# A change to a kernel

A Trainium2 kernel in raw Bass. Each change is traced through the code before it is run; then its result is given, and at the end why.

## The inputs

The reference program's inputs, by name, type and shape:

~~~text
x: float32 [32, 112, 320]
ctx_2048: float32 [32, 375, 512]
fside_S_0: float32 [112]
L0_xattn_Wq: float32 [320, 320]
L0_xattn_Wk: float32 [320, 512]
L0_xattn_Wv: float32 [320, 512]
L0_xattn_Wk_ip: float32 [320, 512]
L0_xattn_Wv_ip: float32 [320, 512]
L0_xattn_Wo: float32 [320, 320]
L0_xattn_bo: float32 [320]
L1_xattn_W_q: float32 [320, 320]
L1_xattn_W_k: float32 [512, 320]
L1_xattn_W_v: float32 [512, 320]
L1_xattn_W_k_ip: float32 [512, 320]
L1_xattn_W_v_ip: float32 [512, 320]
L1_xattn_W_out: float32 [320, 320]
L1_xattn_b_out: float32 [320]
~~~

## The kernel

This version passes the check below. Parts that the changes do not touch are left out, as marked.

~~~python
from contextlib import ExitStack
import concourse.bass as bass
from concourse import mybir
from concourse.alu_op_type import AluOpType as ALU
B, S, C, T, E = 32, 112, 320, 375, 512
H, D = 20, 16
TEXT0, TEXT1, NIP = 77, 371, 4
# ... lines 8 to 17 stand in the diff
HALVES = [(0, 12), (12, 20)]
MT = [(0, 0), (128, 0), (192, 64)]
NI = B * NIP
GO = [0, T - NIP, T - NIP + 243]
TEXT_TILE = 3
class Order:
    def __init__(self):
        self.stages, self.nth, self.many = [], {}, {}
        self.ring, self.slot, self.freed = {}, {}, {}
    def add(self, kind, *key):
        self.many[kind] = self.many.get(kind, 0) + 1
        self.nth[kind, key] = self.many[kind]
        self.stages.append((kind, key))
    def at(self, kind, *key):
        return self.nth[kind, key]
    def share(self, buffer, slots, what, signal, value):
        ends = self.ring.setdefault(buffer, [])
        self.slot[buffer, what] = len(ends) % slots
        self.freed[buffer, what] = ends[len(ends) - slots] if len(ends) >= slots else None
        ends.append((signal, value))
def stage_order():
    o = Order()
    later = []
    tile, uses = [0], [0]
    def in_bank(what, signal, value):
        o.share("R", 3, what, signal, value)
    def flush():
        now = later[:]
# ... lines 46 to 53 stand in the diff
        o.share("rem", 2, ("k", b, l, m), "k_low", o.at("k", b, l, m))
    def queries(b, l):
        o.add("q", b, l)
        in_bank(("q", b, l), "q_rem", o.at("q", b, l))
# ... lines 58 to 72 stand in the diff
        def next_tokens():
            if done[0] < len(vs):
# ... lines 75 to 77 left out
        yield
        for b, l, t in todo:
            if l is None:
# ... lines 81 to 97 stand in the diff
        todo = ((n, 0, 0), (b, 1, 0), (b, None, 0), (b, 1, 1), (b, None, 1), (b, 1, 2), (b, None, 2), (n, 0, 1), (n, 0, 2))
        tail = values([x for x in todo if x[0] < B])
        if n < B:
# ... lines 101 to 127 left out
    def scores(b, l, g):
        n = uses[0]
# ... lines 130 to 146 stand in the diff
            n = scores(b, 1, g) if g < NG else None
            if g:
                o.add("y", b, g - 1, prev)
                for j in range(3):
                    in_bank(("y", prev, j), "w_times_y", 3 * (o.many["y"] - 1) + j + 1)
            between(g, False)
# ... lines 153 to 167 stand in the diff
        o.add("o_mm", b, 0)
        in_bank(("o_mm", b, 0), "x_added", o.at("o_mm", b, 0))
        yield
        o.add("x1_T", b)
        in_bank(("x1_T", b), "x1_T_copied", o.at("x1_T", b))
        yield
# ... lines 174 to 179 stand in the diff
        in_bank(("ns_T", b), "ns_sum", o.at("ns_T", b))
        yield
# ... lines 182 to 307 left out
class Waiter:
    def __init__(self, engine):
        self.engine, self.passed = engine, {}
    def wait_ge(self, sem, value):
        if self.passed.get(sem.name, 0) < value:
            self.passed[sem.name] = value
            self.engine.wait_ge(sem, value)
class Steps:
    def __init__(self):
        self.n = 0
    def one(self):
# ... lines 319 to 325 stand in the diff
        def sb(name, shape, dt=fp32):
            return ctx.enter_context(nc.sbuf_tensor(name, shape, dt))
        def pb(name, shape, dt=fp32):
            return ctx.enter_context(nc.psum_tensor(name, shape, dt))
        def sem(name):
            return ctx.enter_context(nc.semaphore(name))
# ... lines 332 to 343 left out
        Qs = [sb(f"Qs{i}", [102, H, S], bf16) for i in range(2)]
        kst = [sb(f"kst{i}", [128, 3, T], bf16) for i in range(2)]
# ... lines 346 to 362 stand in the diff
        xT = sb("xT", [128, 3, 128])
        x1 = [sb(f"x1_{i}", [S, C]) for i in range(2)]
# ... lines 365 to 372 stand in the diff
        mrem = sb("mrem", [2 * H, S])
        ms = sb("ms", [2 * H, 3, S], bf16)
        sip = [sb(f"sip{i}", [S, H, NIP]) for i in range(2)]
        num = sb("num", [S, H, NIP])
        zs = sb("zs", [S, H])
# ... lines 378 to 387 left out
        ident = sb("ident_sb", [128, 128])
        sel = sb("sel_sb", [128, NG, 32])
        mip = sb("mip_sb", [128, 1])
# ... lines 391 to 399 left out
        ST = pb("ST", [128, 3, 512])
        PN = pb("PN", [128, 2, 512])
        PV, NS = PN[:, 0, :], PN[:, 1, :]
        R = [pb(f"R{i}", [128, 512]) for i in range(3)]
# ... lines 404 to 418 stand in the diff
            sem(n) for n in ("d_bound", "d_root", "fused", "fus_less", "ip_exp", "ip_weights", "ip_T", "ip_T_copied",
                             "ip_mm", "ip_added", "num_read"))
        o_T, o_T_copied, o_mm, x_added, x1_T, x1_T_copied = (
            sem(n) for n in ("o_T", "o_T_copied", "o_mm", "x_added", "x1_T", "x1_T_copied"))
        kip_mm, kip_hi, kip_rem, kip_mid, kip_low = (sem(n) for n in ("kip_mm", "kip_hi", "kip_rem", "kip_mid", "kip_low"))
        vip_mm, vip_copied, nip_mm, nip_max, nip_root, csq_made, ones_set, vbd_made = (
            sem(n) for n in ("vip_mm", "vip_copied", "nip_mm", "nip_max", "nip_root", "csq_made", "ones_set", "vbd_made"))
# ... lines 426 to 436 stand in the diff
        d_kr = [[sem(f"d_kr{l}{i}") for i in range(2)] for l in range(2)]
        d_qw = [sem(f"d_qw{i}") for i in range(2)]
        d_qr = [sem(f"d_qr{i}") for i in range(2)]
        d_m = [sem(f"d_m{i}") for i in range(2)]
        d_vw, d_v = sem("d_vw"), sem("d_v")
# ... lines 442 to 445 left out
        at, slot = o.at, o.slot
# ... lines 447 to 454 left out
        for (kind, key), n in o.nth.items():
# ... lines 456 to 458 left out
        for (kind, key), n in o.nth.items():
            if kind == "v_mm" and key[2] != TEXT_TILE:
                user_of_parts[key[3]] = n
        def free(w, buffer, what):
            if o.freed[buffer, what]:
                signal, value = o.freed[buffer, what]
                w.wait_ge(freed_by[signal], value)
        def parts_ready(j, b, l, t):
            return (parts_dve, at("parts_dve", b, l, t)) if ("parts_dve", (b, l, t)) in o.nth else (
# ... lines 468 to 485 stand in the diff
        def tensor(e):
            w = Waiter(e)
            for kind, key in o.stages:
# ... lines 489 to 491 left out
                elif kind == "k":
                    b, l, m = key
                    c0 = 256 if l is None else 128 * m
# ... lines 495 to 503 left out
                    else:
                        w.wait_ge(d_load["wk0"], 16)
                        for k in range(4):
                            e.matmul(r[:, 0:128], wk[0][:, k, c0:c0 + 128], c[:, k, 0:128], start=k == 0, stop=k == 3,
                                     skip_group_check=True)
                        w.wait_ge(d_load["wkip0"], 16)
                        for k in range(3):
                            e.matmul(r[:, TEXT0:T], wk[1][:, k, c0:c0 + 128], c[:, k, TEXT0:T], start=k == 0, stop=False,
                                     skip_group_check=True)
                        e.matmul(r[:, TEXT0:T], wk[1][:, 3, c0:c0 + 128], c[:, 3, TEXT0:T], start=False, stop=True,
                                 skip_group_check=True).then_inc(k_mm, 1)
# ... lines 515 to 585 left out
                elif kind == "s_max":
                    b, l, h0, wide = key
                    n, to = (3, ST) if wide else (2, PN)
# ... lines 589 to 606 left out
                elif kind == "scores":
# ... lines 608 to 611 left out
                    for u in range(3):
                        for h in range(GH):
                            if u < 2 or h < GH - 1:
                                e.matmul(ST[:, u, S * h:S * h + S], Ks[l][0:m, GH * g + h, 128 * u:128 * u + 128],
                                         Qs[l][0:m, GH * g + h, :], start=True, stop=True)
                    h = GH * g + GH - 1
                    e.matmul(ST[:, 2, S * GH - S:S * GH], Ks[l][0:m, h, 256:384], Qs[l][0:m, h, :], start=True,
# ... lines 619 to 645 stand in the diff
                    w.wait_ge(p_round, at("p_round", n))
                    for j in range(3):
                        free(w, "R", ("y", n, j))
                        r, nj = R[slot["R", ("y", n, j)]], ROWS[j]
                        for u in range(j + 1):
# ... lines 651 to 653 left out
                            if u < j:
                                e.matmul(r[0:nj, 0:QW], Gl[0:ROWS[u], q:q + nj], pr[0:ROWS[u], QW * u:QW * u + QW],
                                         start=False, stop=False)
                        e.matmul(r[0:nj, 0:QW], Gl[0:nj, GO[j]:GO[j] + nj], pr[0:nj, QW * j:QW * j + QW], start=False,
# ... lines 658 to 681 stand in the diff
                        free(w, "NS", ("ns", b))
                    for j in range(3):
                        w.wait_ge(w_times_y, 3 * (NG * b + g) + j + 1)
                        e.matmul(NS[32 * j:32 * j + 32, 0:QW], sel[0:ROWS[j], g, :],
                                 w2[n % 2][0:ROWS[j], QW * j:QW * j + QW], start=g == 0, stop=g == NG - 1,
                                 skip_group_check=True).then_inc(ns_mm, 1)
                elif kind == "o_T":
                    b, l = key
# ... lines 690 to 696 stand in the diff
                        e.transpose(r[0:128, S * k:S * k + S], o_sum[:, 128 * k:128 * k + 128], ident[0:S, 0:S])
                    e.transpose(r[0:64, 2 * S:3 * S], o_sum[:, 256:320], ident[0:S, 0:S]).then_inc(o_T, 1)
# ... lines 699 to 729 left out
                elif kind == "ip_mm":
                    b, = key
                    free(w, "R", ("ip_mm", b))
                    w.wait_ge(ip_T_copied, b + 1)
                    w.wait_ge(vbd_made, b + 1)
# ... lines 735 to 741 stand in the diff
                return e.scalar_tensor_tensor(out=to, in0=x, scalar=s, in1=y, op0=op0, op1=op1)
            def parts_sum(to, x):
                return e.tensor_reduce(to, x, X, ALU.add)
# ... lines 745 to 750 stand in the diff
                    j, n = nk[key], TEXT1 if l == 1 else T
                    i = slot["rem", ("k",) + key]
# ... lines 753 to 770 left out
                elif kind == "image_values":
# ... lines 772 to 776 left out
                    e.tensor_scalar(nv, R[slot["R", "image_norms"]][:, 0:NI], EPS2, None, ALU.max).then_inc(nip_max, 1)
                    w.wait_ge(nip_root, 1)
                    e.reciprocal(nv, nv).then_inc(dve_step, own.one())
                    w.wait_ge(dve_step, own.n)
                    e.tensor_scalar(nv, nv, 0.5, None, ALU.mult).then_inc(dve_step, own.one())
                    w.wait_ge(dve_step, own.n)
# ... lines 783 to 789 stand in the diff
                    w.wait_ge(wv_hi, at("weights", l))
                    tt(wvl[l][:], raw, wvh[l][:].bitcast(fp32), ALU.subtract).then_inc(wv_low, 1)
# ... lines 792 to 794 left out
                elif kind == "parts":
                    b, l, t, j, who = key
                    if who == "dve":
# ... lines 798 to 801 left out
                        if j >= 2:
                            w.wait_ge(v_mm, user_of_parts[j - 2])
# ... lines 804 to 816 stand in the diff
                    ps = R[slot["R", ("g", b, t)]][0:n, 128 * t:T]
                    w.wait_ge(g_hi, at("g", b, t))
# ... lines 819 to 822 left out
                elif kind == "q":
                    b, l = key
                    ps = R[slot["R", ("q",) + key]][:, 0:384].rearrange("p (m q) -> p m q", m=3)[:, :, 0:S]
# ... lines 826 to 832 left out
                elif kind == "s_max":
                    b, l, h0, wide = key
                    n, to = (3, ST) if wide else (2, PN)
# ... lines 836 to 841 left out
                    else:
# ... lines 843 to 845 left out
                        e.tensor_copy(sip[b % 2][:, h0:h0 + n, :], to[0:S, 0:n, TEXT1:T]).then_inc(s_max_read, 1)
                elif kind == "m_neg":
                    b, l = key
                    n, m_ = (2 * H, m0) if l == 0 else (H, m1)
                    i = at("m_neg", b, l)
# ... lines 851 to 865 stand in the diff
                    w.wait_ge(p_round, k)
                    if k > 2:
                        w.wait_ge(ns_mm, 3 * (k - 2))
                    if k > NG:
                        w.wait_ge(ns_T, (k - 1) // NG)
                    stt(w2[n % 2][:], p32[n % 2][:], 2.0, pr[:].bitcast(fp32), ALU.mult, ALU.subtract).then_inc(w_made, 1)
                elif kind == "y":
                    b, g, n = key
                    k = at("p_round", n)
                    for j in range(3):
                        nj = ROWS[j]
                        w.wait_ge(y_mm, 3 * (k - 1) + j + 1)
# ... lines 878 to 920 stand in the diff
                    w.wait_ge(o_mm, at("o_mm", b, l))
                    if l == 0:
# ... lines 923 to 925 left out
                        tt(x_[:], r[0:S, 0:C], xn[:], ALU.add).then_inc(x_added, 1)
                    else:
                        w.wait_ge(x1_T, b + 1)
                        tt(x_[:], r[0:S, 0:C], x_[:], ALU.add).then_inc(x_added, 1)
# ... lines 930 to 936 stand in the diff
                        "p (h j g) -> p g h j", j=3, g=32)[:, 0:NG]).then_inc(ns_sum, 1)
                    w.wait_ge(ns_sum, b + 1)
                    w.wait_ge(dve_step, own.n)
                    stt(d2[:].rearrange("p (g h) -> p g h", h=GH), zq[:].rearrange("p (g h) -> p g h", h=GH), EPS2 / 2,
                        by_g, ALU.mult, ALU.max).then_inc(d_bound, 1)
# ... lines 942 to 974 left out
        def scalar(e):
            w = Waiter(e)
            def copy(to, x, scale=1.0):
                return e.activation(to, x, ACT.Copy, scale=scale)
            for kind, key in o.stages:
# ... lines 980 to 1020 left out
                elif kind == "parts":
                    b, l, t, j, who = key
                    if who == "pool":
                        n = 119 if t == 2 else 128
                        w.wait_ge(d_ctx[b % 2], 16 * (b // 2 + 1))
                        if j >= 2:
                            w.wait_ge(v_mm, user_of_parts[j - 2])
                        copy(ch[j % 2][:, :, 0:n], cT[b % 2][:, :, 128 * t:128 * t + n]).then_inc(c_hi, 1)
                elif kind == "v":
                    b, l, t = key
# ... lines 1031 to 1052 stand in the diff
                    ps = R[slot["R", ("g", b, t)]][0:n, 128 * t:T]
# ... lines 1054 to 1076 stand in the diff
                    i = at("q", b, l)
                    w.wait_ge(q_mm, i)
                    if i > 1:
                        w.wait_ge(d_qw[q_before[key][1]], 48 * (q_before[key][0] + 1))
                    copy(qst[:, :, 0, :], ps, 0.25).then_inc(q_hi, 1)
                elif kind == "m_T":
# ... lines 1083 to 1089 left out
                    copy(ms[0:n, 0, :], r[0:n, 0:S]).then_inc(m_hi, 1)
                elif kind == "scores":
                    b, l, g, n = key
                    i = n % 2
# ... lines 1094 to 1106 stand in the diff
                    if k > 1:
                        w.wait_ge(y_mm, 3 * (k - 1))
                        w.wait_ge(w_made, k - 1)
                    e.activation(pr[:].rearrange("p (u q) -> p u q", u=3), ST[:, :, 0:QW], ACT.Exp).then_inc(p_round, 1)
# ... lines 1111 to 1150 left out
        def gpsimd(e):
            w, own = Waiter(e), Steps()
            def less(to, x, y):
                return e.tensor_tensor(to, x, y, ALU.subtract)
            for kind, key in o.stages:
                if kind == "start":
# ... lines 1157 to 1168 stand in the diff
                    w.wait_ge(d_load["small"], 48)
# ... lines 1170 to 1184 left out
                elif kind == "parts":
                    b, l, t, j, who = key
                    if who == "pool":
                        n = 119 if t == 2 else 128
# ... lines 1189 to 1215 stand in the diff
                    less(qst[:, :, 2, :], qrem[:], qst[:, :, 1, :]).then_inc(q_low, 1)
                elif kind == "m_split":
# ... lines 1218 to 1220 left out
                    less(mrem[0:n, :], mrem[0:n, :], ms[0:n, 0, :]).then_inc(pool_step, own.one())
                    w.wait_ge(pool_step, own.n)
# ... lines 1223 to 1235 stand in the diff
                    e.tensor_tensor(vbd[:], vbd[:], bmask[:], ALU.mult).then_inc(vbd_made, 1)
        def sync(e):
# ... lines 1238 to 1245 left out
            for kind, key in o.stages:
# ... lines 1247 to 1293 left out
                elif kind == "k":
                    b, l, m = key
                    j, c0 = nk[key], 256 if l is None else 128 * m
# ... lines 1297 to 1303 left out
                elif kind == "k_stack":
                    b, l, part = key
                    h0, h1 = HALVES[part]
# ... lines 1307 to 1350 left out
        pv_nth, s_nth, l_of, ready_nth, q_before, m_before = {}, {}, {}, {}, {}, {}
        firsts, rounds, q_last, m_last = 0, 0, None, None
        for kind, key in o.stages:
# ... lines 1354 to 1397 left out
    mip = np.ones((128, 1), np.float32)
# ... lines 1399 to 1427 left out
~~~

## The check

Each version is built for the chip and then run in the instruction-level simulator with its race detector on. The run must end, and the outputs must be finite and agree with the reference within bounds. A version can fail by a data race, a semaphore race, a deadlock, NaN or inf, wrong values, a read of memory that it has not written, or a refusal by the build. The simulator fills memory that was never written with NaN and refuses most reads of bytes that still belong to an earlier tile.

## Change 1, to the kernel above

~~~diff
--- before.py
+++ after.py
@@ -8,10 +8,10 @@
 KW = 384
 GH, NG = 4, 5
 QW = GH * S
-PADQ = 128 - S
+FV0, FV1 = D + 1, D + 1 + NIP
 ROWS = [128, 128, 115]
+PV_PARTS = [((0, 1), (2, 3), (4,)), ((0, 1, 2, 3), (4,))]
 EPS2 = 1e-24
-LOG_P = 8.317766166719343
 QPART = [0, 1, 2, 0, 1, 0]
 KPART = [0, 0, 0, 1, 1, 2]
 CT = [(0, 128), (128, 128), (256, 64)]
@@ -46,8 +46,6 @@
         later.clear()
         for stage in now:
             o.add(*stage)
-            if stage[0] == "g4_split":
-                later.append(("w4",) + stage[1:])
     def keys(b, l, m):
         o.add("k", b, l, m)
         in_bank(("k", b, l, m), "k_rem", o.at("k", b, l, m))
@@ -58,15 +56,11 @@
     def tokens(j, b, l, t, who):
         o.add("parts", b, l, t, j, who)
         o.add("parts_" + who, b, l, t)
-    def value_split(b, l, t):
-        o.add("v", b, l, t)
-        o.share("rem", 2, ("v", b, l, t), "v_low", o.at("v", b, l, t))
-        later.append(("v_rest", b, l, t))
     def text_values(b):
         o.add("v_mm", b, 0, TEXT_TILE, tile[0])
-        in_bank(("v", b, 0, TEXT_TILE), "v_whole", o.at("v_mm", b, 0, TEXT_TILE, tile[0]))
+        in_bank(("v", b, 0, TEXT_TILE), "v_copied", o.at("v_mm", b, 0, TEXT_TILE, tile[0]))
         flush()
-        value_split(b, 0, TEXT_TILE)
+        o.add("v", b, 0, TEXT_TILE)
     def values(todo):
         vs = [x for x in todo if x[1] is not None]
         done = [0]
@@ -81,17 +75,17 @@
                 o.add("g", b, t)
                 in_bank(("g", b, t), "g_lo", o.at("g", b, t))
                 if t == 2:
-                    later.append(("g4_split", b))
+                    later.append(("w4", b))
                 if t == 2 and b + 2 < B:
                     o.add("ctx", b + 2, "act")
             else:
                 j = tile[0]
                 tile[0] += 1
                 o.add("v_mm", b, l, t, j)
-                in_bank(("v", b, l, t), "v_whole", o.at("v_mm", b, l, t, j))
+                in_bank(("v", b, l, t), "v_copied", o.at("v_mm", b, l, t, j))
                 next_tokens()
                 flush()
-                value_split(b, l, t)
+                o.add("v", b, l, t)
             yield
     def ahead(b):
         n = b + 1
@@ -130,17 +124,22 @@
         uses[0] += 1
         o.add("scores", b, l, g, n)
         if l == 0:
-            o.share("ST", 1, ("scores", n), "p_hi", n + 1)
+            o.share("ST", 1, ("scores", n), "p_whole", n + 1)
         return n
     def groups0(b, between):
         prev = None
         for g in range(NG + 1):
             n = scores(b, 0, g) if g < NG else None
             between(g)
+            if g in (3, 5):
+                turn(b, 0, g // 2 - 1)
             if g:
                 o.add("pv0", b, g - 1, prev)
-                o.share("PV", 1, ("pv", prev), "pv_read", o.many.get("pv0", 0) + o.many.get("pv1", 0))
+                o.share("PV", 1, ("pv", prev), "pv_read", prev + 1)
             prev = n
+    def turn(b, l, part):
+        o.add("pvT", b, l, part)
+        in_bank(("pvT", b, l, part), "pvT_read", o.at("pvT", b, l, part))
     def groups1(b, between):
         prev = None
         for g in range(NG + 1):
@@ -153,15 +152,19 @@
             if n is not None:
                 o.add("p_round", n)
                 o.share("ST", 1, ("scores", n), "p_round", o.at("p_round", n))
+            if g == 5:
+                turn(b, 1, 0)
             if g:
                 o.add("pv1", b, g - 1, prev)
-                o.share("PV", 1, ("pv", prev), "pv_read", o.many.get("pv0", 0) + o.many.get("pv1", 0))
+                o.share("PV", 1, ("pv", prev), "pv_read", prev + 1)
                 o.add("ns", b, g - 1, prev)
                 if g == 1:
                     o.share("NS", 1, ("ns", b), "ns_read", b + 1)
             between(g, True)
             prev = n
     def finish0(b):
+        turn(b, 0, 2)
+        yield
         o.add("o_T", b, 0)
         in_bank(("o_T", b, 0), "o_T_copied", o.at("o_T", b, 0))
         yield
@@ -174,6 +177,7 @@
         queries(b, 1)
     def finish1(b):
         o.add("v_ip", b)
+        turn(b, 1, 1)
         o.add("ns_copy", b)
         yield
         o.add("ns_T", b)
@@ -319,7 +323,7 @@
         self.n += 1
         return 1
 def xattn_two_layers(nc, a, out):
-    fp32, f32r, bf16, fp16 = mybir.dt.float32, mybir.dt.float32r, mybir.dt.bfloat16, mybir.dt.float16
+    fp32, f32r, bf16 = mybir.dt.float32, mybir.dt.float32r, mybir.dt.bfloat16
     ACT, X = mybir.ActivationFunctionType, mybir.AxisListType.X
     ctx = ExitStack()
     with ctx:
@@ -346,17 +350,14 @@
         rem = [sb(f"rem{i}", [128, T]) for i in range(2)]
         qst = sb("qst", [128, 3, 3, S], bf16)
         qrem = sb("qrem", [128, 3, S])
-        V0t = sb("V0t", [TEXT0, H, 49], bf16)
-        V0 = sb("V0", [128, 3, H, 49], bf16)
-        V1 = sb("V1", [128, 3, H, 61], bf16)
+        V0t = sb("V0t", [TEXT0, H, FV0])
+        V0 = sb("V0", [128, 3, H, FV0])
+        V1 = sb("V1", [128, 3, H, FV1])
         g4 = sb("g4", [128, 3, NIP])
-        g4r = sb("g4r", [128, 3, NIP])
-        g4s = sb("g4s", [128, 3, 3, NIP], bf16)
         Gh = sb("Gh", [128, 729], f32r)
         Gl = sb("Gl", [128, 729], f32r)
         p32 = [sb(f"p32_{i}", [128, 3 * QW]) for i in range(2)]
-        ph = [sb(f"ph_{i}", [128, 3 * QW + PADQ], fp16) for i in range(2)]
-        pl = [sb(f"pl_{i}", [128, 3 * QW + PADQ], fp16) for i in range(2)]
+        pvt = [sb("pvt0", [128, NG, 2 * S]), sb("pvt1", [128, NG, S])]
         pr = sb("pr", [128, 3 * QW], f32r)
         w2 = [sb(f"w2_{i}", [128, 3 * QW]) for i in range(2)]
         xn = sb("xn", [S, C])
@@ -365,8 +366,8 @@
         x1T = sb("x1T", [128, 3, 128])
         oT = x1T[:, :, 0:S]
         o_sum = sb("o", [S, C])
-        acc = [sb(f"acc{i}", [S, 2 * GH, D]) for i in range(2)]
-        rz = sb("rz", [S, 2 * GH])
+        acc = sb("acc", [S, 4 * GH, D])
+        rz = sb("rz", [S, 4 * GH])
         m0 = sb("m0", [S, 2 * H])
         m1 = sb("m1", [S, H])
         mn = sb("mn", [S, 2 * H])
@@ -404,15 +405,13 @@
         k_mm, k_hi, k_rem, k_mid, k_mid_act, k_low, k_ready = (
             sem(n) for n in ("k_mm", "k_hi", "k_rem", "k_mid", "k_mid_act", "k_low", "k_ready"))
         q_mm, q_hi, q_rem, q_mid, q_low = (sem(n) for n in ("q_mm", "q_hi", "q_rem", "q_mid", "q_low"))
-        v_mm, v_whole, v_sub, v_sub_dve, v_mid, v_low = (
-            sem(n) for n in ("v_mm", "v_whole", "v_sub", "v_sub_dve", "v_mid", "v_low"))
+        v_mm, v_copied = (sem(n) for n in ("v_mm", "v_copied"))
         c_hi, parts_dve, parts_pool = (sem(n) for n in ("c_hi", "parts_dve", "parts_pool"))
-        g_mm, g_hi, g_lo, g4_hi, g4_low, w4_copied = (sem(n) for n in ("g_mm", "g_hi", "g_lo", "g4_hi", "g4_low", "w4_copied"))
+        g_mm, g_hi, g_lo, w4_copied = (sem(n) for n in ("g_mm", "g_hi", "g_lo", "w4_copied"))
         s_max_mm, s_max_read, m_neg, m_T, m_hi, m_low = (
             sem(n) for n in ("s_max_mm", "s_max_read", "m_neg", "m_T", "m_hi", "m_low"))
-        s_mm, p_whole, p_hi, p_low, p_low_first, p_round, w_made = (
-            sem(n) for n in ("s_mm", "p_whole", "p_hi", "p_low", "p_low_first", "p_round", "w_made"))
-        pv_mm, pv_read, o_added = (sem(n) for n in ("pv_mm", "pv_read", "o_added"))
+        s_mm, p_whole, p_round, w_made = (sem(n) for n in ("s_mm", "p_whole", "p_round", "w_made"))
+        pv_mm, pv_read, pvT, pvT_read, o_added = (sem(n) for n in ("pv_mm", "pv_read", "pvT", "pvT_read", "o_added"))
         y_mm, w_times_y, ns_mm, ns_read, ns_T, ns_sum = (
             sem(n) for n in ("y_mm", "w_times_y", "ns_mm", "ns_read", "ns_T", "ns_sum"))
         d_bound, d_root, fused, fus_less, ip_exp, ip_weights, ip_T, ip_T_copied, ip_mm, ip_added, num_read = (
@@ -426,11 +425,11 @@
         pads_set, pool_set, oT_ones, v_mask, wv_hi, wv_low = (
             sem(n) for n in ("pads_set", "pool_set", "oT_ones", "v_mask", "wv_hi", "wv_low"))
         act_step, dve_step, pool_step = (sem(n) for n in ("act_step", "dve_step", "pool_step"))
-        freed_by = {"k_rem": k_rem, "k_low": k_low, "q_rem": q_rem, "v_whole": v_whole, "v_low": v_low, "g_lo": g_lo,
+        freed_by = {"k_rem": k_rem, "k_low": k_low, "q_rem": q_rem, "v_copied": v_copied, "g_lo": g_lo,
                     "m_hi": m_hi, "w_times_y": w_times_y, "o_T_copied": o_T_copied, "x_added": x_added,
                     "x1_T_copied": x1_T_copied, "ns_sum": ns_sum, "ip_T_copied": ip_T_copied, "ip_added": ip_added,
                     "kip_rem": kip_rem, "vip_copied": vip_copied, "nip_max": nip_max, "s_max_read": s_max_read,
-                    "p_hi": p_hi, "p_round": p_round, "pv_read": pv_read, "ns_read": ns_read}
+                    "p_whole": p_whole, "p_round": p_round, "pv_read": pv_read, "pvT_read": pvT_read, "ns_read": ns_read}
         d_ctx = [sem(f"d_ctx{i}") for i in range(2)]
         d_x, d_xn = sem("d_x"), sem("d_xn")
         d_kw = [[sem(f"d_kw{l}{i}") for i in range(2)] for l in range(2)]
@@ -468,18 +467,11 @@
                 parts_pool, at("parts_pool", b, l, t))
         def rows(name):
             return a[name].rearrange("(k e) c -> e k c", e=128)
-        def early(l, t):
-            return l == 0 and t in (0, TEXT_TILE)
         def v_place(l, t):
             if t == TEXT_TILE:
                 return V0t, TEXT0
             n = (119 if l == 0 else 115) if t == 2 else 128
             return (V0 if l == 0 else V1)[0:n, t], n
-        early_nth, late_nth = {}, {}
-        for kind, key in o.stages:
-            if kind == "v":
-                which = early_nth if early(*key[1:]) else late_nth
-                which[key] = len(which) + 1
         k_odd = {}
         for key, j in nk.items():
             k_odd[key] = sum(1 for i in nk.values() if i <= j and i % 2 == j % 2)
@@ -619,27 +611,33 @@
                              stop=True).then_inc(s_mm, 1)
                 elif kind == "pv0":
                     b, g, n = key
-                    i = n % 2
-                    w.wait_ge(v_low, at("v", b, 0, 2))
-                    w.wait_ge(p_hi, n + 1)
-                    w.wait_ge(p_low, n + 1)
-                    w.wait_ge(p_low_first, l_of[n][1])
+                    p = p32[n % 2]
+                    w.wait_ge(v_copied, at("v", b, 0, 2))
+                    w.wait_ge(p_whole, n + 1)
                     free(w, "PV", ("pv", n))
-                    for h in range(GH):
-                        hh = GH * g + h
-                        for c in range(2):
-                            for u in ((0,) if c == 0 else (0, 1, 2)):
-                                k = TEXT0 if c == 0 else 119 if u == 2 else 128
-                                v = V0t[0:k, hh, :] if c == 0 else V0[0:k, u, hh, :]
-                                q0, v0 = QW * u + S * h, 98 * h + 49 * c
-                                e.matmul(PV[:, v0:v0 + 49], ph[i][0:k, q0:q0 + 128], v, start=h == 0 and c == 0,
-                                         stop=False, skip_group_check=True)
-                                if h < GH - 1 or c == 0 or u < 2:
-                                    e.matmul(PV[:, v0:v0 + 49], pl[i][0:k, q0:q0 + 128], v, start=False, stop=False,
-                                             skip_group_check=True)
-                    q0, v0 = QW * 2 + S * (GH - 1), 98 * (GH - 1) + 49
-                    e.matmul(PV[:, v0:v0 + 49], pl[i][0:119, q0:q0 + 128], V0[0:119, 2, GH * g + GH - 1, :], start=False,
-                             stop=True, skip_group_check=True).then_inc(pv_mm, 1)
+                    for u in range(-1, 3):
+                        k = TEXT0 if u < 0 else 119 if u == 2 else 128
+                        for h in range(GH):
+                            hh, q0 = GH * g + h, QW * max(u, 0) + S * h
+                            v, c = (V0t[0:k, hh, :], 0) if u < 0 else (V0[0:k, u, hh, :], S)
+                            if u < 2 or h < GH - 1:
+                                e.matmul(PV[32 * h:32 * h + FV0, c:c + S], v, p[0:k, q0:q0 + S], start=u < 0, stop=u == 2,
+                                         skip_group_check=True)
+                    h = GH - 1
+                    e.matmul(PV[32 * h:32 * h + FV0, S:2 * S], V0[0:119, 2, GH * g + h, :],
+                             p[0:119, 2 * QW + S * h:2 * QW + S * h + S], start=False, stop=True,
+                             skip_group_check=True).then_inc(pv_mm, 1)
+                elif kind == "pvT":
+                    b, l, part = key
+                    r = R[slot["R", ("pvT",) + key]]
+                    free(w, "R", ("pvT",) + key)
+                    groups = PV_PARTS[l][part]
+                    w.wait_ge(pv_read, s_nth[b, l, groups[-1]])
+                    blocks = [(g, S * c) for g in groups for c in range(2 - l)]
+                    for i, (g, c) in enumerate(blocks[:-1]):
+                        e.transpose(r[0:S, 128 * i:128 * i + 128], pvt[l][:, g, c:c + S], ident[:])
+                    i, (g, c) = len(blocks) - 1, blocks[-1]
+                    e.transpose(r[0:S, 128 * i:128 * i + 128], pvt[l][:, g, c:c + S], ident[:]).then_inc(pvT, 1)
                 elif kind == "y":
                     b, g, n = key
                     w.wait_ge(g_lo, at("g", b, 2))
@@ -658,24 +656,21 @@
                                  stop=True).then_inc(y_mm, 1)
                 elif kind == "pv1":
                     b, g, n = key
-                    i = n % 2
-                    w.wait_ge(v_low, at("v", b, 1, 2))
-                    w.wait_ge(w4_copied, 3 * (b + 1))
-                    w.wait_ge(p_hi, n + 1)
-                    w.wait_ge(p_low, n + 1)
+                    p = p32[n % 2]
+                    w.wait_ge(v_copied, at("v", b, 1, 2))
+                    w.wait_ge(w4_copied, b + 1)
+                    w.wait_ge(p_whole, n + 1)
                     free(w, "PV", ("pv", n))
-                    for h in range(GH):
-                        hh = GH * g + h
-                        for u in range(3):
-                            q0 = QW * u + S * h
-                            e.matmul(PV[:, 61 * h:61 * h + 61], ph[i][0:ROWS[u], q0:q0 + 128], V1[0:ROWS[u], u, hh, :],
-                                     start=h == 0 and u == 0, stop=False, skip_group_check=True)
-                            if h < GH - 1 or u < 2:
-                                e.matmul(PV[:, 61 * h:61 * h + 61], pl[i][0:ROWS[u], q0:q0 + 128],
-                                         V1[0:ROWS[u], u, hh, :], start=False, stop=False, skip_group_check=True)
-                    q0 = QW * 2 + S * (GH - 1)
-                    e.matmul(PV[:, 183:244], pl[i][0:115, q0:q0 + 128], V1[0:115, 2, GH * g + GH - 1, :], start=False,
-                             stop=True, skip_group_check=True).then_inc(pv_mm, 1)
+                    for u in range(3):
+                        for h in range(GH):
+                            if u < 2 or h < GH - 1:
+                                e.matmul(PV[32 * h:32 * h + FV1, 0:S], V1[0:ROWS[u], u, GH * g + h, :],
+                                         p[0:ROWS[u], QW * u + S * h:QW * u + S * h + S], start=u == 0, stop=u == 2,
+                                         skip_group_check=True)
+                    h = GH - 1
+                    e.matmul(PV[32 * h:32 * h + FV1, 0:S], V1[0:115, 2, GH * g + h, :],
+                             p[0:115, 2 * QW + S * h:2 * QW + S * h + S], start=False, stop=True,
+                             skip_group_check=True).then_inc(pv_mm, 1)
                 elif kind == "ns":
                     b, g, n = key
                     if g == 0:
@@ -690,7 +685,7 @@
                     r = R[slot["R", ("o_T", b, l)]]
                     free(w, "R", ("o_T", b, l))
                     if l == 0:
-                        w.wait_ge(o_added, pv_nth["pv0", b])
+                        w.wait_ge(o_added, 3 * (b + 1))
                     else:
                         w.wait_ge(ip_added, b + 1)
                     for k in range(2):
@@ -735,7 +730,6 @@
                     e.matmul(R[slot["R", ("ip_mm", b)]][0:S, 0:C], prT[:], vbd[:], start=True, stop=True).then_inc(ip_mm, 1)
         def vector(e):
             w, own = Waiter(e), Steps()
-            early_o = [0]
             def tt(to, x, y, op):
                 return e.tensor_tensor(to, x, y, op)
             def stt(to, x, s, y, op0, op1):
@@ -745,6 +739,7 @@
             for kind, key in o.stages:
                 if kind == "start":
                     w.wait_ge(pool_set, 1)
+                    e.memset(PV, 0.0)
                     e.memset(x1T[64:65, 2, :], 1.0).then_inc(oT_ones, 1)
                 elif kind == "k":
                     b, l, m = key
@@ -783,7 +778,7 @@
                 elif kind == "v_mask":
                     w.wait_ge(d_load["mip"], 16)
                     w.wait_ge(pads_set, 2)
-                    e.tensor_copy(V0[:, 0, :, 48:49], mip[:].unsqueeze(1).to_broadcast([128, H, 1])).then_inc(v_mask, 1)
+                    e.tensor_copy(V0[:, 0, :, D:FV0], mip[:].unsqueeze(1).to_broadcast([128, H, 1])).then_inc(v_mask, 1)
                 elif kind == "weights":
                     l, = key
                     raw = (wkip, wvip, wv0raw)[l]
@@ -804,13 +799,6 @@
                         e.tensor_copy(h, c).then_inc(dve_step, own.one())
                         w.wait_ge(dve_step, own.n)
                         tt(lo, c, h.bitcast(fp32), ALU.subtract).then_inc(parts_dve, 1)
-                elif kind == "v":
-                    b, l, t = key
-                    if early(l, t):
-                        to, n = v_place(l, t)
-                        rv = rem[slot["rem", ("v",) + key]][0:n, 0:C].rearrange("p (h d) -> p h d", d=D)
-                        w.wait_ge(v_whole, at("v", *key))
-                        tt(rv, rv, to[:, :, 0:D], ALU.subtract).then_inc(v_sub_dve, 1)
                 elif kind == "g":
                     b, t = key
                     n, gw, q = ROWS[t], T - 128 * t - NIP, GO[t]
@@ -851,15 +839,7 @@
                     w.wait_ge(s_max_read, 8 * i)
                     if i > 1:
                         w.wait_ge(m_T, i - 1)
-                    e.tensor_scalar(mn[:, 0:n], m_[:], -1.0, LOG_P, ALU.mult, ALU.add).then_inc(m_neg, 1)
-                elif kind == "scores":
-                    b, l, g, n = key
-                    i = n % 2
-                    if l == 0:
-                        w.wait_ge(p_hi, n + 1)
-                        if n >= 2:
-                            w.wait_ge(pv_mm, n - 1)
-                        tt(pl[i][:, 0:QW], p32[i][:, 0:QW], ph[i][:, 0:QW], ALU.subtract).then_inc(p_low_first, 1)
+                    e.tensor_scalar(mn[:, 0:n], m_[:], -1.0, None, ALU.mult).then_inc(m_neg, 1)
                 elif kind == "p_round":
                     n, = key
                     k = at("p_round", n)
@@ -878,43 +858,37 @@
                         w.wait_ge(w_made, k)
                         wj = w2[n % 2][0:nj, QW * j:QW * j + QW]
                         tt(wj, R[slot["R", ("y", n, j)]][0:nj, 0:QW], wj, ALU.mult).then_inc(w_times_y, 1)
-                elif kind == "pv0":
-                    b, g, n = key
-                    ps = PV[0:S, 0:98 * GH].rearrange("p (c f) -> p c f", f=49)
-                    w.wait_ge(pv_mm, n + 1)
-                    if n:
-                        w.wait_ge(o_added, n)
-                    e.reciprocal(rz[:].unsqueeze(2), ps[:, :, 48:49])
-                    parts_sum(acc[0][:], ps[:, :, 0:48].rearrange("p c (f d) -> p c d f", d=D)).then_inc(pv_read, 1)
-                    w.wait_ge(pv_read, n + 1)
-                    tt(acc[1][:], acc[0][:], rz[:].unsqueeze(2).to_broadcast([S, 2 * GH, D]), ALU.mult).then_inc(
-                        dve_step, own.one())
-                    w.wait_ge(dve_step, own.n)
-                    if b:
-                        w.wait_ge(o_T, at("o_T", b - 1, 0))
-                    if b >= 2:
-                        w.wait_ge(o_T, at("o_T", b - 2, 1))
-                    a2 = acc[1][:].rearrange("p (h c) d -> p c h d", c=2)
-                    tt(o_sum[:, 64 * g:64 * g + 64].rearrange("p (h d) -> p h d", d=D), a2[:, 0], a2[:, 1],
-                       ALU.add).then_inc(o_added, 1)
-                elif kind == "pv1":
-                    b, g, n = key
-                    ps = PV[0:S, 0:61 * GH].rearrange("p (c f) -> p c f", f=61)
-                    h0 = GH * g
-                    w.wait_ge(pv_mm, n + 1)
-                    if b:
-                        w.wait_ge(num_read, b)
-                        w.wait_ge(o_T, at("o_T", b - 1, 1))
-                    w.wait_ge(o_T, at("o_T", min(b + 1, B - 1), 0))
-                    w.wait_ge(o_added, n)
-                    e.tensor_copy(zs[:, h0:h0 + GH].unsqueeze(2), ps[:, :, 48:49])
-                    e.reciprocal(rz[:, 0:GH].unsqueeze(2), ps[:, :, 48:49])
-                    parts_sum(acc[0][:, 0:GH, :], ps[:, :, 0:48].rearrange("p c (f d) -> p c d f", d=D))
-                    parts_sum(num[:, h0:h0 + GH, :], ps[:, :, 49:61].rearrange("p c (f d) -> p c d f", d=NIP)).then_inc(
-                        pv_read, 1)
-                    w.wait_ge(pv_read, n + 1)
-                    tt(o_sum[:, 64 * g:64 * g + 64].rearrange("p (h d) -> p h d", d=D), acc[0][:, 0:GH, :],
-                       rz[:, 0:GH].unsqueeze(2).to_broadcast([S, GH, D]), ALU.mult).then_inc(o_added, 1)
+                elif kind == "pvT":
+                    b, l, part = key
+                    nb, i = len(PV_PARTS[l][part]) * GH * (2 - l), at("pvT", *key)
+                    ps = R[slot["R", ("pvT",) + key]][0:S, 0:32 * nb].rearrange("p (x f) -> p x f", f=32)
+                    z = rz[:, 0:nb].unsqueeze(2)
+                    w.wait_ge(pvT, i)
+                    if l == 0:
+                        c0 = 128 * part
+                        if b:
+                            w.wait_ge(o_T, at("o_T", b - 1, 0))
+                        if b >= 2:
+                            w.wait_ge(o_T, at("o_T", b - 2, 1))
+                        e.reciprocal(z, ps[:, :, D:D + 1]).then_inc(dve_step, own.one())
+                        w.wait_ge(dve_step, own.n)
+                        tt(acc[:, 0:nb, :], ps[:, :, 0:D], z.to_broadcast([S, nb, D]), ALU.mult).then_inc(pvT_read, 1)
+                        w.wait_ge(pvT_read, i)
+                        halves = acc[:, 0:nb, :].rearrange("p (g c h) d -> p g c (h d)", c=2, h=GH)
+                        tt(o_sum[:, c0:c0 + D * nb // 2].rearrange("p (g f) -> p g f", f=GH * D), halves[:, :, 0, :],
+                           halves[:, :, 1, :], ALU.add).then_inc(o_added, 1)
+                    else:
+                        h0 = 4 * GH * part
+                        if b:
+                            w.wait_ge(num_read, b)
+                            w.wait_ge(o_T, at("o_T", b - 1, 1))
+                        w.wait_ge(o_T, at("o_T", min(b + 1, B - 1), 0))
+                        e.reciprocal(z, ps[:, :, D:D + 1]).then_inc(dve_step, own.one())
+                        e.tensor_copy(zs[:, h0:h0 + nb].unsqueeze(2), ps[:, :, D:D + 1])
+                        e.tensor_copy(num[:, h0:h0 + nb, :], ps[:, :, D + 1:FV1])
+                        w.wait_ge(dve_step, own.n)
+                        tt(o_sum[:, D * h0:D * h0 + D * nb].rearrange("p (h d) -> p h d", d=D), ps[:, :, 0:D],
+                           z.to_broadcast([S, nb, D]), ALU.mult).then_inc(pvT_read, 1)
                 elif kind == "o_mm":
                     b, l = key
                     r, x_ = R[slot["R", ("o_mm", b, l)]], x1[b % 2]
@@ -930,7 +904,7 @@
                 elif kind == "ns_T":
                     b, = key
                     by_g = dsum[:].rearrange("p (g h) -> p g h", h=GH)
-                    w.wait_ge(o_added, pv_nth["pv1", b])
+                    w.wait_ge(pvT_read, at("pvT", b, 1, 1))
                     tt(zq[:], zs[:], zs[:], ALU.mult).then_inc(dve_step, own.one())
                     w.wait_ge(ns_T, b + 1)
                     parts_sum(by_g, R[slot["R", ("ns_T", b)]][0:S, 0:384].rearrange(
@@ -1031,22 +1005,10 @@
                     to, n = v_place(l, t)
                     scale = mip[:, 0:1] if l == 0 and t == 0 else 1.0
                     ps = R[slot["R", ("v",) + key]][0:n, 0:C].rearrange("p (h d) -> p h d", d=D)
-                    rv = rem[slot["rem", ("v",) + key]][0:n, 0:C].rearrange("p (h d) -> p h d", d=D)
                     w.wait_ge(v_mm, at("v", *key))
                     if b:
                         w.wait_ge(pv_mm, pv_nth["pv1" if l else "pv0", b - 1])
-                    free(w, "rem", ("v",) + key)
-                    copy(rv, ps, scale)
-                    copy(to[:, :, 0:D], ps, scale).then_inc(v_whole, 1)
-                elif kind == "v_rest":
-                    b, l, t = key
-                    to, n = v_place(l, t)
-                    rv = rem[slot["rem", ("v",) + key]][0:n, 0:C].rearrange("p (h d) -> p h d", d=D)
-                    if early(l, t):
-                        w.wait_ge(v_sub_dve, early_nth[key])
-                    else:
-                        w.wait_ge(v_sub, late_nth[key])
-                    copy(to[:, :, D:2 * D], rv).then_inc(v_mid, 1)
+                    copy(to[:, :, 0:D], ps, scale).then_inc(v_copied, 1)
                 elif kind == "g":
                     b, t = key
                     n, gw, q = ROWS[t], T - 128 * t - NIP, GO[t]
@@ -1054,23 +1016,17 @@
                     w.wait_ge(g_mm, at("g", b, t))
                     if b:
                         w.wait_ge(y_mm, 3 * NG * b)
-                        w.wait_ge(g4_hi, b)
+                        w.wait_ge(w4_copied, b)
                     copy(Gh[0:n, q:q + n], ps[:, 0:n], 0.5)
                     if gw > n:
                         copy(Gh[0:n, q + n:q + gw], ps[:, n:gw])
                     copy(g4[0:n, t, :], ps[:, gw:gw + NIP]).then_inc(g_hi, 1)
-                elif kind == "g4_split":
+                elif kind == "w4":
                     b, = key
                     w.wait_ge(g_hi, at("g", b, 2))
                     if b:
-                        w.wait_ge(w4_copied, 3 * b)
-                    copy(g4s[:, :, 0, :], g4[:]).then_inc(g4_hi, 1)
-                elif kind == "w4":
-                    b, = key
-                    w.wait_ge(g4_low, b + 1)
-                    for u in range(3):
-                        copy(V1[:, u, :, 49:61], g4s[:, u, :, :].rearrange("p a n -> p (a n)").unsqueeze(1).to_broadcast(
-                            [128, H, 12])).then_inc(w4_copied, 1)
+                        w.wait_ge(pv_mm, pv_nth["pv1", b - 1])
+                    copy(V1[:, :, :, D + 1:FV1], g4[:].unsqueeze(2).to_broadcast([128, 3, H, NIP])).then_inc(w4_copied, 1)
                 elif kind == "q":
                     b, l = key
                     ps = R[slot["R", ("q",) + key]][:, 0:384].rearrange("p (m q) -> p m q", m=3)[:, :, 0:S]
@@ -1094,13 +1050,18 @@
                     st = ST[:, :, 0:QW]
                     w.wait_ge(s_mm, n + 1)
                     if n >= 2:
-                        w.wait_ge(p_low, n - 1)
-                        if n - 2 in l_of:
-                            w.wait_ge(p_low_first if l_of[n - 2][0] == 0 else w_made, l_of[n - 2][1])
+                        w.wait_ge(pv_mm, n - 1)
+                        if l_of[n - 2][0] == 1:
+                            w.wait_ge(w_made, l_of[n - 2][1])
                     e.activation(p32[i][:].rearrange("p (u q) -> p u q", u=3), st, ACT.Exp).then_inc(p_whole, 1)
-                    if n >= 2:
-                        w.wait_ge(pv_mm, n - 1)
-                    e.activation(ph[i][:, 0:3 * QW].rearrange("p (u q) -> p u q", u=3), st, ACT.Exp).then_inc(p_hi, 1)
+                elif kind in ("pv0", "pv1"):
+                    b, g, n = key
+                    l = int(kind == "pv1")
+                    part = [g in groups for groups in PV_PARTS[l]].index(True)
+                    w.wait_ge(pv_mm, n + 1)
+                    if b:
+                        w.wait_ge(pvT, at("pvT", b - 1, l, part))
+                    copy(pvt[l][:, g, :], PV[:, 0:(2 - l) * S]).then_inc(pv_read, 1)
                 elif kind == "p_round":
                     n, = key
                     k = at("p_round", n)
@@ -1157,12 +1118,9 @@
                     for t_ in Ks:
                         k_pads = e.memset(t_[:, :, 360:KW], 0.0)
                     k_pads.then_inc(pads_set, 1)
-                    e.memset(V0t[:, :, 48:49], 1.0)
-                    e.memset(V0[:, 1:3, :, 48:49], 1.0).then_inc(pads_set, 1)
-                    e.memset(V1[:, :, :, 48:49], 1.0)
-                    for i in range(2):
-                        e.memset(ph[i][:, :], 0.0)
-                        e.memset(pl[i][:, :], 0.0)
+                    e.memset(V0t[:, :, D:FV0], 1.0)
+                    e.memset(V0[:, 1:3, :, D:FV0], 1.0).then_inc(pads_set, 1)
+                    e.memset(V1[:, :, :, D:D + 1], 1.0)
                     e.memset(g4[:], 0.0)
                     e.memset(x1T[:], 0.0).then_inc(pool_set, 1)
                 elif kind == "weights_done":
@@ -1189,27 +1147,6 @@
                         w.wait_ge(c_hi, at("parts_pool", b, l, t))
                         less(cl[j % 2][:, :, 0:n], cT[b % 2][:, :, 128 * t:128 * t + n],
                              ch[j % 2][:, :, 0:n].bitcast(fp32)).then_inc(parts_pool, 1)
-                elif kind == "v":
-                    b, l, t = key
-                    if not early(l, t):
-                        to, n = v_place(l, t)
-                        rv = rem[slot["rem", ("v",) + key]][0:n, 0:C].rearrange("p (h d) -> p h d", d=D)
-                        w.wait_ge(v_whole, at("v", *key))
-                        less(rv, rv, to[:, :, 0:D]).then_inc(v_sub, 1)
-                elif kind == "v_rest":
-                    b, l, t = key
-                    to, n = v_place(l, t)
-                    rv = rem[slot["rem", ("v",) + key]][0:n, 0:C].rearrange("p (h d) -> p h d", d=D)
-                    w.wait_ge(v_mid, at("v_rest", *key))
-                    less(to[:, :, 2 * D:3 * D], rv, to[:, :, D:2 * D]).then_inc(v_low, 1)
-                elif kind == "g4_split":
-                    b, = key
-                    w.wait_ge(g4_hi, b + 1)
-                    less(g4r[:], g4[:], g4s[:, :, 0, :]).then_inc(pool_step, own.one())
-                    w.wait_ge(pool_step, own.n)
-                    e.tensor_copy(g4s[:, :, 1, :], g4r[:]).then_inc(pool_step, own.one())
-                    w.wait_ge(pool_step, own.n)
-                    less(g4s[:, :, 2, :], g4r[:], g4s[:, :, 1, :]).then_inc(g4_low, 1)
                 elif kind == "q":
                     i = at("q", *key)
                     w.wait_ge(q_mid, i)
@@ -1223,13 +1160,6 @@
                     e.tensor_copy(ms[0:n, 1, :], mrem[0:n, :]).then_inc(pool_step, own.one())
                     w.wait_ge(pool_step, own.n)
                     less(ms[0:n, 2, :], mrem[0:n, :], ms[0:n, 1, :]).then_inc(m_low, 1)
-                elif kind == "scores":
-                    b, l, g, n = key
-                    i, c = n % 2, QW if l == 0 else 0
-                    w.wait_ge(p_hi, n + 1)
-                    if n >= 2:
-                        w.wait_ge(pv_mm, n - 1)
-                    less(pl[i][:, c:3 * QW], p32[i][:, c:3 * QW], ph[i][:, c:3 * QW]).then_inc(p_low, 1)
                 elif kind == "v_ip":
                     b, = key
                     w.wait_ge(d_v, 16 * (b + 1))
~~~

### Trace

1. Hunks in order.
 - Constants: PADQ and LOG_P go; FV0 = 17, FV1 = 21 and PV_PARTS come.
 - Stage order: value_split, v_rest and g4_split go, and w4 is queued directly. ST for layer 0 is freed by p_whole and PV by pv_read at prev + 1. New stage pvT takes a slot of R.
 - Buffers: V0t, V0, V1 become fp32; ph, pl, g4r, g4s go; pvt[0], pvt[1] come; acc and rz are resized.
 - Semaphores: the v_*, p_* and g4_* splits collapse to v_copied and p_whole; pvT and pvT_read come.
 - Tensor: pv0 and pv1 use V as stationary and p32 as moving operand, output at `PV[32 * h:...]`; pvT transposes.
 - Vector: memset of PV; the softmax division moves to pvT.
 - Scalar: one exp, then `copy(pvt[l][:, g, :], PV[...])`; w4 is one copy.
 - Pool: the split subtractions and the ph/pl memsets go.

2. Shapes of pv0. `V0t[0:77, hh, :]` is [77, 17] and p is [77, 112], so the output is [17, 112] at partitions 0, 32, 64, 96. Each fits its 32-partition quadrant, and the Trainium skill's tensor page allows column tiles at all four starts. Both operands are fp32. Columns reach 2·112 = 224 of 512. For pv1 the output is 21 rows, still under 32.

3. Is the accumulation right when columns S..2S never see start=True? At u = -1 every head starts in its own quadrant, which clears the bits of that whole bank in that quadrant. At u = 0 columns 112..223 find clear bits and overwrite; u = 1, 2 add. The PSUM page of the Trainium skill gives exactly this zero region (bank × quadrants written). In pv1, head 1's start at u = 0 clears only quadrant 1, so head 0 keeps its sum. The printed NS matmuls use the same quadrant starts at 32j.

4. Does the scalar copy read unwritten PSUM? It takes 128 partitions, but rows 17..31 (or 21..31) of each quadrant get no matmul output from pv. `e.memset(PV, 0.0)` covers the full bank first; s_max may leave finite scores there. Transposed, finite gap rows land only in columns 17..31 (in layer 1, 21..31) of each block, which the layer's reads among `ps[:, :, 0:D]`, `D:D + 1` and `D + 1:FV1` skip.

5. Is that memset ordered before the first PN writer? It is Vector's first work, before every k_rem; s_max needs K, so it comes after Vector's later increments. Vector completes in order and the next instruction's semaphore covers it.

6. The exp. Scalar at scores n waits `pv_mm, n - 1`, the matmul that last read `p32[n % 2]`, and w_made if l_of[n-2] is layer 1. For n = 2: pv_mm ≥ 1. The removed waits protected only pl and ph, which are gone. ST for layer 0 is freed at n + 1 by p_whole, the only remaining reader; layer 1 still waits p_round.

7. PV and pvt. Scalar waits pv_mm n + 1, then bumps pv_read to n + 1, matching `share(..., prev + 1)`. pvt reuse waits `pvT` of (b-1, l, part). The part lookup gives g = 0, 1 → 0; 2, 3 → 1; 4 → 2 in layer 0; 0..3 → 0, 4 → 1 in layer 1.

8. Turn order. In groups0, g = 3 gives 3//2-1 = 0, after pv0 of groups 0 and 1; g = 5 gives part 1, after pv0(3); part 2 comes in finish0 after pv0(4). In groups1, turn(b,1,0) at g = 5 follows pv1(3). The tensor wait uses `s_nth[b, l, groups[-1]]`, whose filling is left out; its counterpart pv_nth serves as a semaphore count. Tensor's waits in pvT point to earlier stages, so no cycle shows there.

9. Bank R in pvT: at most 4 blocks × 128 = 512 columns. Part (4,) of layer 1 has one block; `blocks[:-1]` is empty and the last transpose increments. The slot is released by pvT_read at the pvT index; Vector raises it once per pvT after its last PSUM read, in both layers.

10. Vector arithmetic. Layer 0, part 0: nb = 16, with x running over g, c, h; `(g c h)` matches the block order. o_sum gets columns 0..127, then 128..255, then 256..319 with nb = 8. o_added rises 3 per b, and o_T waits 3(b + 1). Layer 1: h0 = 0 with nb = 16, then 16 with nb = 4, filling 20 heads.

11. Could acc or rz be overwritten early? In layer 0 the product waits dve_step of its reciprocal, issued after the previous halves sum that read acc. In layer 1, part 1's reciprocal writes rz after part 0's product read it, with no named wait. Both are Vector instructions on a strict FIFO queue, and the vector page says the next op starts when the pipe has emptied; the stale hazard it records is read-after-write. This ends as low risk.

12. V writes. Scalar waits pv_mm of b-1 before refilling V0 or V1, and tensor waits v_copied at (b, l, 2). The mask column was formerly chained through v_sub_dve; now Vector's v_mask is followed on that engine by m_neg, on which the scores depend, provided the left-out order puts v_mask before it. The ones in V1 come before pool_set.

13. w4: g4 [128, 3, 4] broadcasts to [128, 3, 20, 4], three free dims. It waits for pv1 of b-1, and the next g waits w4_copied b. pv1 waits b + 1. One flush suffices where two were needed. g4 rows past 115 were zeroed.

14. Without LOG_P every p shrinks by one constant factor in fp32. It cancels against the sum, and num, zs and w·y scale consistently. In the `share` ring, rem is now used by k alone through k_low, each earlier. Space shrinks: ph and pl free 10,880 bytes against 6,720 for pvt.

15. No failure was found on the printed lines. The riskiest access is the 128-partition copy of PV, closed by `e.memset(PV, 0.0)`; next are the rz reuse and the output at partition 96. The forecast is a pass.

Verdict before the run: it passes the check (chance of passing: 71 in 100).

### Result

The version failed with a data race.

~~~text
RaceCondition: Single-core race (core 0)
WRITE(rz) without proper synchronization with prior op READ(rz) which is DVE instruction #164, but this WRITE is only synchronized with DVE instructions through #161.
Prior Instruction I-21876 : DVE TensorTensor wait:S[dve_step]>=15 out=[dt.float32@o_set:[[320, 112], [1, 256]]] in=[dt.float32@R2_set:[[512, 112], [32, 16], [1, 16]], dt.float32@rz_set:[[16, 112], [1, 16], [0, 16]]] op=AluOpType.mult  update:S[pvT_read]++1
Current Instruction I-21878 : DVE Reciprocal wait:S[pvT]>=8 out=[dt.float32@rz_set:[[16, 112], [1, 4]]] in=[dt.float32@R0_set+16:[[512, 112], [32, 4]]]  update:S[dve_step]++1
~~~

## Trying a fix

Step 11 reached this fault and rated it low risk. DVE #164 is layer 1 part 0's product; the `pvT>=8` reciprocal is part 1's, synchronized only through #161. Queue order is insufficient: the repair needs a wait on the preceding product's `pvT_read` before `rz` is rewritten.

~~~diff
--- before.py
+++ after.py
@@ -865,4 +865,5 @@
                     z = rz[:, 0:nb].unsqueeze(2)
                     w.wait_ge(pvT, i)
+                    w.wait_ge(pvT_read, i - 1)
                     if l == 0:
                         c0 = 128 * part
~~~

Each `pvT` product raises `pvT_read` once, so `i - 1` covers the previous reader of `rz` in either layer. For i = 1 the value is 0 and Waiter emits nothing. The awaited product is earlier on Vector, so no cycle arises. Layer 0's `acc` is already covered by the reciprocal's `dve_step`. No buffer grows. What remains is a fault in later batches or in left-out lines, such as shared banks or values; a pass is likely. Chance of passing: 85 in 100.

The patched version passed the check.

The run confirms that the missing completion order on `rz` was the whole failure; the patched version was not run on a chip. The patch cures the fault. In layer 1 it lets part 1's reciprocal start only once the preceding product has completed. Within layer 0 it adds nothing, since `Waiter` has already passed that count at the halves sum. No other printed place needs mending for this pair.

## Why change 1 failed

The deciding rule is the race detector's: program order on Vector does not order a read before a later write, so a wait or an explicit drain must cover the read. The `dve_step` wait in part 0 stands before the product, on the reciprocal, and so cannot cover the product's own read.

Before the change, the pv1 branch had `w.wait_ge(o_added, n)` ahead of its `rz` reciprocal, and in that branch `o_added` was raised by the product that read `rz`.

Chip harm is unclear: the vector page of the Trainium skill warns that an op not held starts before the pipe has emptied, but measures only stale read-after-write on one engine, not this write-after-read.

The trace in hindsight. Step 11 had the exact pair and closed it as low risk because the queue is strict FIFO. Issue order was taken for completion order. The vector page goes on to say that the gap it describes is not a data-visibility fence and that an op not held starts earlier, and the absence of a measured write-after-read hazard is no ordering rule.

The printed code showed the answer: the old pv0 and pv1 branches waited `o_added` before rewriting `rz`, and the new layer-1 branch has neither that wait nor layer 0's `w.wait_ge(pvT_read, i)`. No step listed the waits removed from the old pv1 branch. Step 11's `acc` argument is different: there a `dve_step` wait on a later Vector instruction stands before the write, and the patched version passed with that left as it was.

Step 6 is wrong that the removed waits protected only `pl` and `ph`: the `p_low` and `p_low_first` waits ahead of the first exp kept it from overwriting `p32` while the Pool and Vector subtractions still read it. This did no harm, because the change removes those readers too.

The byte sums of step 14 (10,880 and 6,720) recount correctly. Step 15 ranked the pair second and still forecast a pass.

To carry over. When a rewritten Vector block reuses a scratch tile, list the waits of the removed block and require, before each rewrite, a semaphore wait covering the last reader or, where that reader is on the same engine, such a wait or an explicit drain.
